# A change to a kernel

A Trainium2 kernel in Tile for eight cores. Each change is traced through the code before it is run; then its result is given, and at the end why.

## The inputs

From the reference program:

~~~python
kernel_name = 'mk_flamingo_gated_d1_seqx_r2_3cc987'
~~~

The reference program's inputs, by name, type and shape, before any split over the cores:

~~~text
x: bfloat16 [8, 512, 1024]
ctx_2048: bfloat16 [8, 512, 1024]
g_xattn: bfloat16 [1]
g_ffn: bfloat16 [1]
L0_xattn_time_decay: bfloat16 [1024]
L0_xattn_time_first: bfloat16 [1024]
L0_ffn_w1: bfloat16 [4096, 1024]
L0_ffn_b1: bfloat16 [4096]
L0_ffn_w2: bfloat16 [1024, 4096]
L0_ffn_b2: bfloat16 [1024]
~~~

## The kernel

This version passes the check below.

~~~python
import math
from contextlib import ExitStack
from concourse import bass, mybir
from concourse.libnrt import PhysicalAddress, get_dma_mask_from_physical, logical_to_physical_core_id
from concourse.masks import make_identity
F = mybir.dt.float32
FR = mybir.dt.float32r
B = mybir.dt.bfloat16
H = mybir.dt.float16
ACT = mybir.ActivationFunctionType
OP = mybir.AluOpType
AX = mybir.AxisListType.X
ENG = mybir.EngineType
EIGHT = ("core_a", "core_b", "hbm")
GROUPS = [list(range(8))]
MAGIC = 1536.0
QMAX = 127.0
C28 = 28.0 * math.log(2.0)
NEG = -1.0e30
def input_shard_spec():
    return {
        "x": (EIGHT, None, None),
        "ctx_2048": (EIGHT, None, None),
        "L0_ffn_w1": (EIGHT, None),
        "L0_ffn_w2": (EIGHT, None),
    }
def kernel(tc, ins, outs):
    nc = tc.nc
    with nc.allow_low_precision(reason="float32r, fp16 and bf16 intermediates"):
        with tc.manual_schedule(engines={ENG.PE, ENG.DVE, ENG.Activation}):
            _body(tc, nc, ins, outs[0])
def _body(tc, nc, ins, out):
    v, s, g, pe, sy = nc.vector, nc.scalar, nc.gpsimd, nc.tensor, nc.sync
    x_in, c_in = ins["x"][0], ins["ctx_2048"][0]
    w1_in, w2_in = ins["L0_ffn_w1"], ins["L0_ffn_w2"]
    with ExitStack() as st:
        P = st.enter_context(tc.sbuf_pool(name="persist", bufs=1))
        PB = st.enter_context(tc.sbuf_pool(name="pb", bufs=2))
        PS = st.enter_context(tc.psum_pool(name="ps", bufs=2))
        def bank(shape, dt, name, tag):
            return PS.tile(shape, dt, name=name, tag=tag)
        st1 = ExitStack()
        S1 = st1.enter_context(tc.sbuf_pool(name="s1", bufs=1, side="right"))
        R1 = st1.enter_context(tc.sbuf_pool(name="r1", bufs=2, side="right"))
        x = S1.tile([128, 4, 1024], B, name="x")
        ctx = S1.tile([128, 4, 1024], B, name="ctx")
        w1x = P.tile([128, 6, 1024], B, name="w1", tag="W1_3")
        w1 = w1x[:, 0:4]
        nD = w1x[:, 4:6].rearrange("p a (b f) -> p (a b) f", f=512)
        w2 = P.tile([128, 4096], B, name="w2")
        pack = P.tile([48, 128], B, name="pack")
        gb = P.tile([128, 2], B, name="gb")
        b2b = P.tile([128, 1024], B, name="b2b")
        for a in (0, 2, 1, 3):
            sy.dma_start(out=x[:, a, :], in_=x_in[a * 128 : (a + 1) * 128, :])
        sy.dma_start(out=gb[:, 0:1], in_=ins["g_xattn"][:].partition_broadcast(128))
        sy.dma_start(out=gb[:, 1:2], in_=ins["g_ffn"][:].partition_broadcast(128))
        sy.dma_start(out=pack[0:32, :], in_=ins["L0_ffn_b1"].rearrange("(a p) -> a p", p=128))
        sy.dma_start(out=pack[32:40, :], in_=ins["L0_xattn_time_decay"].rearrange("(a p) -> a p", p=128))
        sy.dma_start(out=pack[40:48, :], in_=ins["L0_xattn_time_first"].rearrange("(a p) -> a p", p=128))
        sy.dma_start(out=w1[:, 0, :], in_=w1_in[0:128, :])
        sy.dma_start(out=ctx[:], in_=c_in.rearrange("(a p) c -> p a c", p=128))
        sy.dma_start(out=w1[:, 1:4, :], in_=w1_in[128:512, :].rearrange("(a p) c -> p a c", p=128))
        own = (sy.partition_id() // 4) * 2048
        sy.dma_start(out=w2[:, 0:2048], in_=w2_in[:, bass.ds(own, 2048)])
        sy.dma_start(out=w2[:, 2048:4096], in_=w2_in[:, bass.ds(2048 - own, 2048)])
        sy.dma_start(out=b2b[:], in_=ins["L0_ffn_b2"][:].partition_broadcast(128))
        idf = P.tile([128, 128], F, name="idf")
        make_identity(nc, idf[:])
        onf = P.tile([128, 128], F, name="onf")
        g.memset(onf[:], 1.0)
        cst = P.tile([128, 4], F, name="cst")
        g.memset(cst[:, 0:1], MAGIC)
        g.memset(cst[:, 1:2], -0.5)
        g.memset(cst[:, 2:3], -MAGIC)
        g.memset(cst[:, 3:4], 2 * MAGIC)
        idb = P.tile([128, 128], B, name="idb")
        idh = P.tile([128, 128], H, name="idh")
        idn = P.tile([128, 128], H, name="idn")
        idr = P.tile([128, 128], FR, name="idr")
        onr = S1.tile([128, 128], FR, name="onr")
        mnr = S1.tile([128, 128], FR, name="mnr")
        mnb = S1.tile([128, 128], B, name="mnb")
        wrm = S1.tile([128, 512], B, name="wrm")
        v.tensor_copy(idb[:], idf[:])
        v.tensor_copy(idr[:], idf[:])
        v.tensor_copy(idh[:], idf[:])
        v.tensor_scalar(idn[:], idf[:], -1.0, None, OP.mult)
        v.tensor_copy(onr[:], onf[:])
        v.tensor_scalar(mnr[:], onf[:], 1.0 / 1024, None, OP.mult)
        v.tensor_scalar(mnb[:], onf[:], 1.0 / 1024, None, OP.mult)
        v.memset(wrm[:], 0.0)
        dif = S1.tile([128, 129], B, name="dif")
        g.memset(dif[:], 0.0)
        g.affine_select(out=dif[:], in_=dif[:], compare_op=OP.not_equal, fill=1.0, base=0,
                        pattern=[[-1, 129]], channel_multiplier=1)
        g.affine_select(out=dif[:], in_=dif[:], compare_op=OP.not_equal, fill=-1.0, base=1,
                        pattern=[[-1, 129]], channel_multiplier=1)
        S = S1.tile([128, 8, 513], F, name="S")
        g.memset(S[:, :, 0:1], NEG)
        gg = S1.tile([128, 4, 513], F, name="gg")
        g.memset(gg[:, :, 0:1], 0.0)
        def warm(n, tag, after=False, src=wrm):
            if after:
                v.memset(wrm[:, 0:2], 0.0)
            wp = bank([128, 512], F, "wp", tag)
            for i in range(n):
                pe.matmul(wp[:], idb[:], src[:, 0:512], start=True, stop=True, skip_group_check=True)
        th = P.tile([128, 2], F, name="th")
        ngr = S1.tile([128, 128], FR, name="ngr")
        gih = S1.tile([128, 128], H, name="gih")
        s.preload_act_table_set("sigmoid_and_others")
        prm = P.tile([128, 48], F, name="prm")
        b1c, uc = prm[:, 0:32], prm[:, 40:48]
        wc = P.tile([128, 8], F, name="wc")
        ew = P.tile([128, 8], F, name="ew")
        stats = S1.tile([128, 4, 2, 6], F, name="stats")
        mv = S1.tile([128, 4, 2], F, name="mv")
        rs = S1.tile([128, 4], F, name="rs")
        nm = S1.tile([128, 4], F, name="nm")
        xn = S1.tile([128, 4, 1024], FR, name="xn")
        ve = S1.tile([128, 4], F, name="ve")
        def bn(a):
            for j in range(2):
                v.bn_stats(stats[:, a, j, :], x[:, a, j * 512 : (j + 1) * 512])
            v.bn_aggr(mv[:, a, :], stats[:, a].rearrange("p j c -> p (j c)"))
            v.tensor_scalar(ve[:, a : a + 1], mv[:, a, 1:2], 0.0, 1e-5, OP.max, OP.add)
        def rstd(a, n):
            s.activation(rs[:, a : a + n], ve[:, a : a + n], ACT.Ln)
            s.activation(rs[:, a : a + n], rs[:, a : a + n], ACT.Exp, scale=-0.5)
        def nmean(eng, a, n=1):
            eng.scalar_tensor_tensor(nm[:, a : a + n], mv[:, a : a + n, 0], -1.0, rs[:, a : a + n], OP.mult, OP.mult)
        s.activation(xn[:, 2], x[:, 2], ACT.Identity, accum_out=stats[:, 2, 0, 0:1])
        s.activation(xn[:, 2], x[:, 2], ACT.Square, accum_out=stats[:, 2, 0, 1:2])
        bn(0)
        g.tensor_tensor(rs[:, 0:1], ve[:, 0:1], cst[:, 1:2], OP.pow)
        g.tensor_scalar(nm[:, 0:1], mv[:, 0, 0:1], rs[:, 0:1], -1.0, OP.mult, OP.mult)
        g.tensor_scalar(xn[:, 0], x[:, 0], rs[:, 0:1], nm[:, 0:1], OP.mult, OP.add)
        s.activation(th[:], gb[:], ACT.Tanh)
        s.preload_act_table_set("natural_log_exp_and_others")
        bn(1)
        rstd(1, 1)
        v.tensor_scalar(mv[:, 2, 0:1], stats[:, 2, 0, 0:1], 1.0 / 1024, None, OP.mult)
        v.bn_stats(stats[:, 3, 0, :], x[:, 3, 0:512])
        v.tensor_tensor(stats[:, 2, 0, 2:3], mv[:, 2, 0:1], mv[:, 2, 0:1], OP.mult)
        v.bn_stats(stats[:, 3, 1, :], x[:, 3, 512:1024])
        v.scalar_tensor_tensor(mv[:, 2, 1:2], stats[:, 2, 0, 1:2], 1.0 / 1024, stats[:, 2, 0, 2:3], OP.mult, OP.subtract)
        v.bn_aggr(mv[:, 3, :], stats[:, 3].rearrange("p j c -> p (j c)"))
        g.tensor_scalar(nm[:, 1:2], mv[:, 1, 0:1], rs[:, 1:2], -1.0, OP.mult, OP.mult)
        g.tensor_scalar(xn[:, 1], x[:, 1], rs[:, 1:2], nm[:, 1:2], OP.mult, OP.add)
        v.tensor_scalar(ve[:, 2:4], mv[:, 2:4, 1], 0.0, 1e-5, OP.max, OP.add)
        rstd(2, 2)
        pk = bank([128, 48], B, "pk", "st")
        pe.transpose(pk[:], pack[:], idb[0:48, 0:48])
        v.tensor_copy(prm[:], pk[:])
        nmean(v, 2)
        s.activation(xn[:, 2, 0:640], x[:, 2, 0:640], ACT.Identity, bias=nm[:, 2:3], scale=rs[:, 2:3])
        v.tensor_scalar(xn[:, 3], x[:, 3], mv[:, 3, 0:1], rs[:, 3:4], OP.subtract, OP.mult)
        v.tensor_scalar(xn[:, 2, 640:1024], x[:, 2, 640:1024], mv[:, 2, 0:1], rs[:, 2:3], OP.subtract, OP.mult)
        s.activation(wc[:], prm[:, 32:40], ACT.Exp)
        s.activation(ew[:], wc[:], ACT.Exp, scale=-1.0)
        sw = P.tile([128, 4, 2], F, name="sw")
        W1 = [P.tile([128, 8, 8, 128], B, name=f"W1_{a}") for a in range(2)]
        W1 += [P.tile([128, 8, 8, 128], B, name="W1_2"), None]
        sw1a = P.tile([128, 4, 8, 1], F, name="sw1a")
        wq = {}
        def w1_scale(a):
            v.tensor_reduce(sw[:, a, 0:1], w1[:, a, :], AX, OP.max, apply_absolute_value=True)
            v.tensor_scalar(sw[:, a, 0:1], sw[:, a, 0:1], 1.0 / QMAX, 1e-8, OP.mult, OP.max)
            v.reciprocal(sw[:, a, 1:2], sw[:, a, 0:1])
            wq[a] = q = PB.tile([128, 1024], H, name="q")
            g.tensor_scalar(q[:], w1[:, a], sw[:, a, 1:2], MAGIC, OP.mult, OP.add)
        def q_clamp(a):
            v.tensor_scalar(wq[a][:], wq[a][:], MAGIC - QMAX, MAGIC + QMAX, OP.max, OP.min)
        def w1_tr(a, tags):
            q = wq[a]
            ps = [bank([128, 4, 128], F, "tp", tag) for tag in tags]
            for h in range(2):
                single = h == a % 2
                for k in range(4):
                    halves = (h,) if single else (0, 1)
                    for x in halves:
                        pe.matmul(ps[h][:, k], q[:, x * 512 + k * 128 : x * 512 + k * 128 + 128],
                                  idh[:] if single and h == 0 else idn[:],
                                  start=(k == 0 and x == halves[0]), stop=(k == 3 and x == halves[-1]),
                                  skip_group_check=True)
            wq[a] = ps
        def w1_evac(a, act, wt, h):
            cols, offs = ((2, 3), (-MAGIC, 2 * MAGIC)) if a % 2 == 0 else ((3, 0), (2 * MAGIC, MAGIC))
            dst, src = wt[:, 4 * h : 4 * h + 4], wq[a][h][:]
            if act:
                s.activation(dst, src, ACT.Identity, bias=cst[:, cols[h] : cols[h] + 1])
            else:
                v.tensor_scalar(dst, src, offs[h], None, OP.add)
        def q_tr(a, tag):
            tp = bank([128, 8, 128], H, "tp", tag)
            for k in range(8):
                pe.transpose(tp[:, k], wq[a][:, k * 128 : (k + 1) * 128], idh[:])
            wq[a] = tp
        def gather(*parts):
            outs = [dst for dst, src in parts]
            with tc.collective(replica_groups=GROUPS, shared_outs=outs, sems=1) as cc:
                i = 0
                for dst, src in parts:
                    i += cc.remote_dma_broadcast_einops(dst, src, remote_sem=cc.sems[0], repeat="R p f -> S p R f")
                cc.wait_inc(cc.sems[0], i, acquire=outs)
        class Gather:
            def __init__(self, *outs):
                self.outs, self.inc = list(outs), 0
                self.block = tc.collective(replica_groups=GROUPS, shared_outs=self.outs, sems=1)
                self.cc = self.block.__enter__()
            def send(self, dst, src):
                self.inc += self.cc.remote_dma_broadcast_einops(dst, src, remote_sem=self.cc.sems[0],
                                                                repeat="R p f -> S p R f")
            def done(self):
                self.cc.wait_inc(self.cc.sems[0], self.inc, acquire=self.outs)
                self.block.__exit__(None, None, None)
        def q_evac(a, act=False):
            wt = PB.tile([128, 8, 128], B, name="wt")
            if act:
                s.activation(wt[:], wq.pop(a)[:], ACT.Identity, bias=cst[:, 2:3])
            else:
                v.tensor_scalar(wt[:], wq.pop(a)[:], MAGIC, None, OP.subtract)
            return wt
        def W1flat(a):
            return W1[a][:].rearrange("p r k f -> p r (k f)")
        def w1_parts(a, wt):
            return (sw1a[:, a], sw[:, a, 0:1]), (W1flat(a), wt[:].rearrange("p k f -> p (k f)"))
        def emit_k(ps, c, more):
            for a in range(4):
                pe.matmul(ps[:, a * 128 : (a + 1) * 128], xn[:, a, c * 128 : (c + 1) * 128], idr[:],
                          start=(a == 0), stop=(a == 3 and not more), skip_group_check=True)
        nkm = S1.tile([128, 8], F, name="nkm")
        nbs = S1.tile([128, 8], F, name="nbs")
        bg = S1.tile([128, 8], F, name="bg")
        eks, kps = {}, {}
        def kmat(c):
            kps[c] = kp = bank([128, 512], F, "kp", ("k", "k", "st")[c % 3])
            emit_k(kp, c, False)
        def kview(c):
            return xn[:, :, c * 128 : (c + 1) * 128]
        def km(c):
            kp = kps.pop(c)
            v.tensor_reduce(nkm[:, c : c + 1], kp[:], AX, OP.max, negate=True)
            ek = R1.tile([128, 512], F, name="ek", bufs=4)
            s.activation(ek[:], kp[:], ACT.Exp, bias=nkm[:, c : c + 1])
            s.copy(kview(c).bitcast(F), kp[:].rearrange("p (a f) -> p a f", a=4))
            eks[c] = ek
        def sscan(c):
            v.tensor_tensor_scan(S[:, c, 1:513], ew[:, c : c + 1].to_broadcast([128, 512]), eks.pop(c)[:], 0.0,
                                 OP.mult, OP.add)
        def ln(c):
            s.activation(S[:, c, 1:513], S[:, c, 1:513], ACT.Ln, scale=float(2.0**28))
        sss, dvs, xps, dps, pps, sqs, stat, es = {}, {}, {}, {}, {}, {}, {}, {}
        x1 = P.tile([128, 8, 512], FR, name="x1")
        def dpm(c):
            g.tensor_tensor(kview(c).bitcast(F), kview(c).bitcast(F),
                            S[:, c, 0:512].rearrange("p (a f) -> p a f", a=4), OP.subtract)
        def gates(c):
            dp = kview(c).bitcast(F)
            gc = gg[:, c % 4, 1:513].rearrange("p (a f) -> p a f", a=4)
            s.activation(gc, dp, ACT.Sigmoid, bias=bg[:, c : c + 1], scale=-1.0)
            sss[c] = R1.tile([128, 512], F, name="ss", bufs=4)
            s.activation(sss[c][:].rearrange("p (a f) -> p a f", a=4), dp, ACT.Sigmoid, bias=nbs[:, c : c + 1], scale=-1.0)
        def dvm(c):
            dvs[c] = dv = bank([128, 512], F, "dv", "dv")
            for a in range(4):
                n = 129 if a < 3 else 128
                pe.matmul(dv[:, a * 128 : a * 128 + n], ctx[:, a, c * 128 : (c + 1) * 128], dif[:, 0:n],
                          start=(a == 0), stop=(a == 3), skip_group_check=True)
        def xpm(c):
            xps[c] = xp = bank([128, 512], F, "xp", ("xp", "xp", "k", "k")[c % 4])
            n = 0
            for a in range(4):
                for lhs, rhs in ((x, idb), (ctx, gih)):
                    pe.matmul(xp[:, a * 128 : (a + 1) * 128], lhs[:, a, c * 128 : (c + 1) * 128], rhs[:],
                              start=(n == 0), stop=False, skip_group_check=True)
                    n += 1
        def escan(c):
            es[c] = e = R1.tile([128, 512], F, name="e", bufs=3)
            v.tensor_tensor_scan(e[:], gg[:, c % 4, 0:512], dvs.pop(c)[:], 0.0, OP.mult, OP.add)
        def ppm(c):
            pps[c] = pp = R1.tile([128, 512], FR, name="pp")
            eng = g if c in POOL_PP else v
            eng.tensor_tensor(pp[:], es.pop(c)[:], sss.pop(c)[:], OP.mult)
        def xfm(c):
            pe.matmul(xps[c][:], ngr[:], pps.pop(c)[:], start=False, stop=True, skip_group_check=True)
        def x1c(c):
            xp = xps.pop(c)
            sqs[c] = sq = R1.tile([128, 512], B, name="sq", bufs=4)
            s.copy(x1[:, c], xp[:])
            if c in (4, 5, 7):
                s.activation(sq[:], xp[:], ACT.Square)
            elif c == 6:
                v.tensor_tensor(sq[:], x1[:, c].bitcast(F), x1[:, c].bitcast(F), OP.mult)
            else:
                g.tensor_tensor(sq[:], x1[:, c].bitcast(F), x1[:, c].bitcast(F), OP.mult)
        def stats2(c):
            if c == 0:
                stat[0] = bank([128, 512], F, "sm", "st")
                stat[1] = bank([128, 512], F, "sq_ps", "st")
            pe.matmul(stat[0][:], mnr[:], x1[:, c], start=(c == 0), stop=(c == 7), skip_group_check=True)
            pe.matmul(stat[1][:], mnb[:], sqs.pop(c)[:], start=(c == 0), stop=(c == 7), skip_group_check=True)
        POOL_PP = (2, 5)
        v.tensor_scalar(gih[:], idf[:], th[:, 0:1], None, OP.mult)
        v.tensor_scalar(ngr[:], idf[:], th[:, 0:1], -1.0, OP.mult, OP.mult)
        kmat(0)
        kmat(1)
        kmat(2)
        for c in range(8):
            km(c)
            if c + 3 < 8:
                kmat(c + 3)
            if c >= 1:
                sscan(c - 1)
                ln(c - 1)
                dpm(c - 1)
            if c == 2:
                xpm(0)
                dvm(0)
            if c == 3:
                xpm(1)
                dvm(1)
            if c == 6:
                warm(3, "st", True)
        warm(3, "st", True)
        sscan(7)
        ln(7)
        v.scalar_tensor_tensor(nbs[:], uc, C28, nkm[:], OP.add, OP.add)
        v.scalar_tensor_tensor(bg[:], wc[:], C28, nkm[:], OP.add, OP.add)
        v.tensor_scalar(nbs[:], nbs[:], -1.0, None, OP.mult)
        v.tensor_scalar(bg[:], bg[:], -1.0, None, OP.mult)
        warm(8, "st", True)
        w1_scale(0)
        s.preload_act_table_set("sigmoid_and_others")
        dpm(7)
        for i in range(9):
            if i < 8:
                gates(i)
            if 3 <= i < 8:
                x1c(i - 3)
            if i < 8:
                escan(i)
            if 1 <= i < 7:
                dvm(i + 1)
                xpm(i + 1)
            if i in (4, 5):
                stats2(i - 4)
            if i == 7:
                w1_tr(0, ("dv", "dv"))
            if 1 <= i < 9:
                ppm(i - 1)
                xfm(i - 1)
            if i == 1:
                q_clamp(0)
            if i >= 6:
                stats2(i - 4)
        ZT = ("xp", "xp", "dv", "dv", "k", "st", "k", "st")
        zs = {}
        def z_a(c):
            zs[c] = zp = bank([128, 512], F, "zp", ZT[c])
            pe.matmul(zp[:], idr[:], x1[:, c], start=True, stop=False, skip_group_check=True)
        x1c(5)
        wt0 = PB.tile([128, 8, 128], B, name="wt")
        w1_evac(0, False, wt0, 0)
        x1c(6)
        x1c(7)
        w1_evac(0, False, wt0, 1)
        gather(*w1_parts(0, wt0))
        w1_scale(1)
        for c in (5, 6, 7):
            stats2(c)
        z_a(0)
        z_a(1)
        z_a(2)
        z_a(4)
        rst = S1.tile([128, 512], F, name="rst")
        m2 = R1.tile([128, 512], F, name="m2", tag="e", bufs=3)
        nmr = S1.tile([1, 512], FR, name="nmr")
        s.activation(m2[:], stat[0][:], ACT.Square)
        s.preload_act_table_set("natural_log_exp_and_others")
        v.tensor_tensor(rst[:], stat[1][:], m2[:], OP.subtract)
        v.tensor_scalar(rst[:], rst[:], 0.0, 1e-5, OP.max, OP.add)
        v.tensor_scalar(nmr[:], stat[0][0:1, :], -1.0, None, OP.mult)
        q_clamp(1)
        am = S1.tile([128, 8], F, name="am")
        xh = S1.tile([128, 8, 512], F, name="xh", tag="S")
        azs = {}
        def absz(c):
            if c == 3 or c >= 5:
                z_a(c)
            pe.matmul(zs[c][:], onr[0:1, :], nmr[:], start=False, stop=True, skip_group_check=True)
            azs[c] = az = R1.tile([128, 512], F, name="az", tag="ek", bufs=4)
            s.activation(az[:], zs[c][:], ACT.Abs)
        s.activation(rst[:], rst[:], ACT.Ln)
        s.activation(rst[:], rst[:], ACT.Exp, scale=-0.5)
        absz(0)
        absz(1)
        for c in range(8):
            if c >= 2:
                absz(c)
            az = azs.pop(c)
            v.tensor_tensor_reduce(az[:], az[:], rst[:], 1.0, 0.0, OP.mult, OP.max, am[:, c : c + 1])
        z0 = R1.tile([128, 512], F, name="z0", tag="e", bufs=3)
        s.copy(z0[:], zs[4][:])
        zc = {4: z0}
        for c in (7, 6, 5):
            zc[c] = R1.tile([128, 512], F, name="zc", tag="ss", bufs=4)
            s.copy(zc[c][:], zs[c][:])
            g.tensor_tensor(xh[:, c], zc[c][:], rst[:], OP.mult)
        g.tensor_tensor(xh[:, 4], zc[4][:], rst[:], OP.mult)
        def scale_send(cols, name, tag):
            loc = P.tile([128, 1], F, name=name + "l")
            v.tensor_reduce(loc[:], cols, AX, OP.max)
            bp = bank([128, 128], F, "bp", tag)
            pe.matmul(bp[:], loc[:].to_broadcast([128, 128]), idf[:], start=True, stop=True)
            v.tensor_reduce(loc[:], bp[:], AX, OP.max)
            al = P.tile([128, 8, 1], F, name=name + "a")
            gather((al[:], loc[:]))
            return al
        def scale_recv(al, name):
            sc = P.tile([128, 2], F, name=name + "s")
            v.tensor_reduce(sc[:, 0:1], al[:].rearrange("p r f -> p (r f)"), AX, OP.max)
            v.tensor_scalar(sc[:, 0:1], sc[:, 0:1], 1.0 / QMAX, 1e-8, OP.mult, OP.max)
            v.reciprocal(sc[:, 1:2], sc[:, 0:1])
            return sc
        def xhm(c):
            v.tensor_tensor(xh[:, c], zc.get(c, zs[c])[:], rst[:], OP.mult)
        s.preload_act_table_set("gelu_and_others")
        al = scale_send(am[:], "gx", "k")
        w1_tr(1, ("st", "st"))
        warm(6, "k")
        for c in (3, 2):
            zc[c] = R1.tile([128, 512], F, name="zc", tag="ek", bufs=4)
            s.copy(zc[c][:], zs[c][:])
            g.tensor_tensor(xh[:, c], zc[c][:], rst[:], OP.mult)
        xhm(0)
        wt1 = PB.tile([128, 8, 128], B, name="wt")
        w1_evac(1, False, wt1, 0)
        w1_evac(1, True, wt1, 1)
        gather(*w1_parts(1, wt1))
        warm(4, "k")
        sx = scale_recv(al, "gx")
        xq = P.tile([128, 8, 512], B, name="xq")
        ssc = P.tile([128, 2, 4, 8], F, name="ssc")
        def xq_a(eng, c, n):
            t = R1.tile([128, 2, 512], H, name="xq16", tag="ss", bufs=4)[:, 0:n]
            if eng is s:
                s.activation(t, xh[:, c : c + n], ACT.Identity, bias=cst[:, 0:1], scale=sx[:, 1:2])
            else:
                eng.tensor_scalar(t, xh[:, c : c + n], sx[:, 1:2], MAGIC, OP.mult, OP.add)
            return t, c, n
        def xq_b(t, c, n):
            v.tensor_scalar(t, t, MAGIC - QMAX, MAGIC + QMAX, OP.max, OP.min)
        def xq_c(t, c, n):
            v.tensor_scalar(xq[:, c : c + n], t, MAGIC, None, OP.subtract)
        def xq_d(k, t):
            v.tensor_tensor(nD[:, k], xq[:, k + 4], xq[:, k], OP.subtract)
        a7 = xq_a(v, 7, 1)
        a6 = xq_a(s, 6, 1)
        xq_b(*a7)
        xq_c(*a7)
        a4 = xq_a(s, 4, 1)
        xq_b(*a6)
        xq_c(*a6)
        a5 = xq_a(s, 5, 1)
        xhm(1)
        xq_b(*a4)
        xq_c(*a4)
        a0 = xq_a(v, 0, 1)
        a1 = xq_a(s, 1, 1)
        xq_b(*a5)
        xq_c(*a5)
        a3 = xq_a(s, 3, 1)
        a2 = xq_a(s, 2, 1)
        for t in (a0, a1, a3, a2):
            xq_b(*t)
            xq_c(*t)
            xq_d(t[1], t)
        st1.close()
        S2 = st.enter_context(tc.sbuf_pool(name="s2", bufs=1, side="right"))
        R2 = st.enter_context(tc.sbuf_pool(name="r2", bufs=2, side="right"))
        HT = [S2.tile([128, 8, 512], F, name="h0")]
        hm = P.tile([128, 33], F, name="hm")
        HT.append(W1[0][:].rearrange("p r k f -> p r (k f)").bitcast(F))
        TAGS = ("k", "dv", "xp", "st")
        sw2 = P.tile([128, 6], F, name="sw2")
        frow = S2.tile([128, 8, 128], F, name="frow")
        WD = S2.tile([128, 2, 8, 8, 128], B, name="WD", tag="WD")
        WX = S2.tile([128, 2, 8, 8, 128], B, name="WX")
        xb = [S2.tile([128, 1024], B, name=f"xb{a}") for a in range(3)]
        def w2_part(a):
            v.tensor_reduce(sw2[:, a : a + 1], w2[:, a * 1024 : (a + 1) * 1024], AX, OP.max, apply_absolute_value=True)
        def w2_scale():
            v.tensor_reduce(sw2[:, 4:5], sw2[:, 0:4], AX, OP.max)
            v.tensor_scalar(sw2[:, 4:5], sw2[:, 4:5], 1.0 / QMAX, 1e-8, OP.mult, OP.max)
            v.reciprocal(sw2[:, 5:6], sw2[:, 4:5])
        rows = {}
        def w2_dg():
            rows[0] = dg = P.tile([128, 128], F, name="dg", tag="dg")
            v.tensor_scalar(dg[:], idf[:], sw2[:, 4:5], None, OP.mult)
        def w2_row(tag):
            rows[1] = bp = bank([128, 128], F, "bp", tag)
            pe.matmul(bp[:], onf[:], rows[0][:], start=True, stop=True)
        def w2_row2():
            row = P.tile([128, 128], F, name="row", tag="dg")
            v.tensor_copy(row[:], rows[1][:])
            rows[2] = row
        def w2_q(a):
            wq[4 + a] = q = PB.tile([128, 1024], H, name="q")
            s.activation(q[:], w2[:, a * 1024 : (a + 1) * 1024], ACT.Identity, bias=cst[:, 0:1], scale=sw2[:, 5:6])
        def w2_diff(c):
            v.tensor_tensor(wq[6 + c][:], wq[6 + c][:], wq[4 + c][:], OP.subtract)
        def w2_send(a):
            if a < 2:
                wt, dst = q_evac(4 + a, a == 0), WD[:, a]
            else:
                wt, dst = PB.tile([128, 8, 128], B, name="wt"), WX[:, a - 2]
                s.copy(wt[:], wq.pop(4 + a)[:])
            return dst.rearrange("p r k f -> p r (k f)"), wt[:].rearrange("p k f -> p (k f)")
        def b2s():
            v.tensor_scalar(b2b[:], b2b[:], th[:, 1:2], None, OP.mult)
        xt = {}
        def xbt(n, tag):
            a, j = n // 2, n % 2
            if len(xb) == a:
                xb.append(PB.tile([128, 1024], B, name=f"xb{a}", tag="q"))
            xt[n] = tp = bank([128, 4, 128], FR, "tpx", tag)
            for c in range(4):
                pe.transpose(tp[:, c], x1[:, j * 4 + c, a * 128 : (a + 1) * 128], idr[:])
        def xbc(n, dve=False):
            a, j = n // 2, n % 2
            dst, src = xb[a][:, j * 512 : (j + 1) * 512], xt.pop(n)[:].bitcast(F).rearrange("p c f -> p (c f)")
            if dve:
                v.tensor_copy(dst, src)
            else:
                s.copy(dst, src)
        nY1, Y6x, Y7x = (R2.tile([128, 4, 256], B, name="yx", tag="h16", bufs=3) for n in range(3))
        WS = WD[:, 1].rearrange("p r k f -> p (r k f)")
        nDc = WS[:, 0:2048].rearrange("p (k f) -> p k f", k=4)
        XS = [[WS[:, 2048 + (4 * b + n) * 512 : 2560 + (4 * b + n) * 512].rearrange("p (k f) -> p k f", k=4)
               for n in range(4)] for b in range(2)]
        pairs = [((0, n), (1, n)) for n in range(4, 8)] + [((1, n), (1, n + 2)) for n in range(2)]
        pairs += [((2, n), (3, n)) for n in range(8)]
        LAST = len(pairs) - 1
        def Bx(k, q):
            return xq[:, 4 * k : 4 * k + 4, q * 256 : (q + 1) * 256]
        def scales(a):
            v.tensor_scalar(ssc[:, 0, a], sw1a[:, a, :, 0], sx[:, 0:1], None, OP.mult)
            v.tensor_scalar(ssc[:, 1, a], sw1a[:, a, :, 0], sx[:, 0:1], -1.0, OP.mult, OP.mult)
        def Ax(a, r, h):
            return W1[a][:, r, 4 * h : 4 * h + 4]
        def A00(p):
            (a, r), _ = pairs[p]
            return XS[p % 2][3] if a == 1 else Ax(a, r, 0)
        def nS0(p):
            (a, r), _ = pairs[p]
            return Ax(a, r, 0 if a == 1 else 1)
        ps0 = [bank([128, 512], F, "mm", TAGS[r]) for r in range(4)]
        for n, k in enumerate((7, 6, 4, 5, 0, 1, 3, 2)):
            for r in range(4):
                pe.matmul(ps0[r][:], W1[0][:, r, k, :], (nD if k < 4 else xq)[:, k, :], start=(n == 0), stop=(n == 7))
        def gelu0(r):
            s.activation(HT[0][:, r], ps0[r][:], ACT.Gelu, bias=b1c[:, r * 4 : r * 4 + 1], scale=ssc[:, 1, 0, r : r + 1])
        b01, b10 = {}, {}
        def half_mm(ps, lhs, rhs, start, stop):
            for k in range(4):
                pe.matmul(ps[:], lhs[:, k, :], rhs[:, k, :], start=start and k == 0, stop=stop and k == 3,
                          skip_group_check=True)
        def hquad(t, q):
            return HT[t[0]][:, t[1], q * 256 : (q + 1) * 256]
        def hgelu(t, q, src, neg):
            a, r = t
            it = r * 4 + a
            s.activation(hquad(t, q), src, ACT.Gelu, bias=b1c[:, it : it + 1], scale=ssc[:, neg, a, r : r + 1])
        def pair_x(p, eng=g):
            (a, r), (b, q) = pairs[p]
            x1_, x6_, x7_, a00 = XS[p % 2]
            if a == 1:
                v.tensor_tensor(a00, Ax(a, r, 1), Ax(a, r, 0), OP.subtract)
            eng.tensor_tensor(x1_, Ax(b, q, 1), A00(p), OP.subtract)
            eng.tensor_tensor(x6_, x1_, Ax(b, q, 0), OP.subtract)
            eng.tensor_tensor(x7_, x1_, nS0(p), OP.subtract)
        def pair_a(p):
            t0, t1 = pairs[p]
            b01[p] = bank([128, 256], F, "mm", "k")
            b10[p] = bank([128, 256], F, "mm", "dv")
            b11 = bank([128, 256], F, "mm", "xp")
            d = nD if p < 2 else nDc
            half_mm(b01[p], A00(p), d[:, :, 256:512], True, False)
            half_mm(b10[p], Ax(*t1, 1), d[:, :, 0:256], True, False)
            half_mm(b11, XS[p % 2][0], nY1, True, True)
            e = hquad(t0, 0)
            s.copy(e, b01[p][:])
            v.tensor_tensor(e, e, b10[p][:], OP.add)
            v.tensor_tensor(e, b11[:], e, OP.subtract)
        def pair_b(p):
            t0, t1 = pairs[p]
            half_mm(b01[p], nS0(p), Bx(1, 1), False, False)
            half_mm(b10[p], Ax(*t1, 0), Bx(0, 0), False, False)
            hgelu(t0, 1, b01[p][:], 1)
            hgelu(t1, 0, b10[p][:], 1)
        def pair_c(p):
            t0, t1 = pairs[p]
            half_mm(b10[p], XS[p % 2][1], Y6x, False, True)
            half_mm(b01[p], XS[p % 2][2], Y7x, False, True)
            e = hquad(t0, 0)
            v.tensor_tensor(hquad(t1, 1), e, b10.pop(p)[:], OP.add)
            v.tensor_tensor(e, e, b01.pop(p)[:], OP.add)
        def pair_gelu(p):
            t0, t1 = pairs[p]
            hgelu(t1, 1, hquad(t1, 1), 0)
            hgelu(t0, 0, hquad(t0, 0), 0)
        def hmax(col, src):
            v.tensor_reduce(hm[:, col : col + 1], src, AX, OP.max, apply_absolute_value=True)
        def pair_max(p):
            (a, r), (b, q) = pairs[p]
            hmax(5 + 2 * p, HT[b][:, q])
            hmax(4 + 2 * p, HT[a][:, r])
        G = {}
        def w1_first():
            W1[3] = P.tile([128, 8, 8, 128], B, name="W1_3", tag="W1_3")
            G[0] = Gather(sw1a[:, 2], W1flat(2), sw1a[:, 3], W1flat(3))
        def w1_more(a):
            wt = PB.tile([128, 8, 128], B, name="wt")
            for h in range(2):
                w1_evac(a, True, wt, h)
            for part in w1_parts(a, wt):
                G[0].send(*part)
        def w2_first():
            G[1] = Gather(frow[:], *(x[:, n].rearrange("p r k f -> p r (k f)") for x, n in ((WD, 0), (WX, 0), (WX, 1))))
        pside = {
            0: lambda: (w1_tr(2, ("st", "st")), q_clamp(3), w1_first(), w1_more(2)),
            1: lambda: (w1_tr(3, ("st", "st")), w1_more(3), w2_part(0)),
            2: lambda: w2_part(1),
            3: lambda: (w2_part(2), G[0].done()),
            4: lambda: (w2_part(3), scales(2), scales(3), w2_scale(), w2_dg()),
            5: lambda: (w2_row("st"), w2_q(0), w2_q(2), q_clamp(4)),
            6: lambda: (w2_row2(), q_clamp(6), w2_diff(0), q_tr(4, "st"), w2_first(), G[1].send(*w2_send(0))),
            7: lambda: (q_tr(6, "st"), G[1].send(frow[:], rows[2][:]), G[1].send(*w2_send(2))),
            8: lambda: (w2_q(3), b2s()),
            9: lambda: (w2_q(1), q_clamp(7)),
            10: lambda: (q_clamp(5), w2_diff(1), q_tr(7, "st")),
            11: lambda: G[1].send(*w2_send(3)),
            LAST: lambda: G[1].done(),
        }
        scales(0)
        s.copy(nDc, nD)
        g.tensor_tensor(Y7x[:], Bx(1, 0), Bx(1, 1), OP.add)
        g.tensor_tensor(Y6x[:], Bx(0, 0), Bx(0, 1), OP.add)
        w1_scale(2)
        v.scalar_tensor_tensor(nY1[:], Bx(0, 0), -1.0, Bx(1, 1), OP.mult, OP.subtract)
        pair_x(0, v)
        pair_x(1)
        gelu0(0)
        gelu0(1)
        pair_a(0)
        scales(1)
        q_clamp(2)
        gelu0(2)
        gelu0(3)
        pair_b(0)
        w1_scale(3)
        for n in range(4):
            hmax(n, HT[0][:, n])
        for p in range(LAST + 1):
            if p < LAST:
                if p == 5:
                    HT.append(P.tile([128, 8, 512], F, name="h2", tag="W1_1"))
                    HT.append(W1[2][:].rearrange("p r k f -> p r (k f)").bitcast(F))
                pair_a(p + 1)
            else:
                hmax(30, hquad(pairs[p][0], 1))
                for n in range(4):
                    xbt(n, TAGS[(1 + n) % 4])
            if p:
                pair_gelu(p - 1)
            pair_c(p)
            if p + 2 <= LAST:
                pair_x(p + 2, v if p == 4 else g)
            if p < LAST:
                pair_b(p + 1)
            if p:
                pair_max(p - 1)
            if p in pside:
                pside[p]()
        pair_gelu(LAST)
        for n in range(4):
            xbc(n)
        hmax(31, HT[3][:, 7])
        hmax(32, HT[2][:, 7, 0:256])
        warm(3, "st", src=b2b)
        al2 = scale_send(hm[:], "gh", "k")
        for n in range(4, 8):
            xbt(n, TAGS[(1 + n) % 4])
            xbc(n, n == 7)
        q_tr(5, "st")
        gather(w2_send(1))
        warm(4, "st", src=b2b)
        sh = scale_recv(al2, "gh")
        V = [HT[a][:].bitcast(B).rearrange("p r (t f) -> p r t f", t=2) for a in range(4)]
        EE = P.tile([128, 4, 4, 128], F, name="EE", tag="w2")
        E = [EE[:, n] for n in range(4)]
        X1 = P.tile([128, 2, 4, 8, 128], B, name="X1", tag="x1")
        pieces = [(0, 512, 512), (1, 512, 512), (2, 0, 512), (3, 0, 512)]
        pieces += [(a, c, 256) for a in (2, 3) for c in (512, 768)] + [(a, c, 256) for a in (0, 1) for c in (0, 256)]
        own_out, evs = {}, {}
        def ev_tile(pool, tag, ns):
            e = pool.tile([128, 8 * sum(pieces[n][2] for n in ns)], B, name="ev", tag=tag)
            at = 0
            for n in ns:
                w = pieces[n][2]
                own_out[n] = e[:, at : at + w]
                evs[n] = e[:, at + w : at + 8 * w].rearrange("p (r f) -> p r f", r=7)
                at += 8 * w
        def A(a, t, k):
            return V[a][:, k * 4 : k * 4 + 4, t, 0:256]
        def Y5(a):
            return V[a][:, 0:4, 0, 256:512]
        def Y2(a):
            return V[a][:, 0:4, 1, 256:512]
        def Y1(a):
            return V[a][:, 4:8, 0, 256:512]
        h16 = {}
        def qa(eng, a, t, k, r0=0, n=4):
            src = HT[a][:, k * 4 + r0 : k * 4 + r0 + n, t * 256 : (t + 1) * 256]
            h16[a, t, k, r0] = d = R2.tile([128, 4, 256], H, name="h16", bufs=3)[:, 0:n]
            if eng is s:
                s.activation(d, src, ACT.Identity, bias=cst[:, 0:1], scale=sh[:, 1:2])
            else:
                v.tensor_scalar(d, src, sh[:, 1:2], MAGIC, OP.mult, OP.add)
        def qb(a, t, k, r0=0, n=4):
            d = h16[a, t, k, r0]
            v.tensor_scalar(d, d, MAGIC - QMAX, MAGIC + QMAX, OP.max, OP.min)
        def qc(a, t, k, r0=0, n=4):
            v.tensor_scalar(A(a, t, k)[:, r0 : r0 + n], h16.pop((a, t, k, r0)), MAGIC, None, OP.subtract)
        KK = [(a, rr) for a in range(4) for rr in range(4)]
        def step(ps, lhs, rhs, j, a, rr, start, stop, cols=slice(0, 4)):
            it = rr * 4 + a
            pe.matmul(ps[:], lhs(a)[:, rr, j * 128 : (j + 1) * 128], rhs(it // 8)[:, cols, it % 8, :],
                      start=start, stop=stop, skip_group_check=True)
        def product(pss, lhs, rhs, start=True, stop=True, js=(0, 1), cols=slice(0, 4), inter=False):
            seq = [(j, kk) for kk in KK for j in js] if inter else [(j, kk) for j in js for kk in KK]
            for j, (a, rr) in seq:
                step(pss[j], lhs, rhs, j, a, rr, start and (a, rr) == (0, 0), stop and (a, rr) == (3, 3), cols)
        def r4(ps):
            return ps[:].rearrange("p (r f) -> p r f", f=128)
        def fin(n, ps, add=None):
            a, h0, w = pieces[n]
            nb, b0 = w // 128, h0 // 128
            fr = frow[:, b0 : b0 + nb, :]
            tmp = PB.tile([128, 4, 128], F, name="tmp", tag="wt")[:, 0:nb]
            o = own_out[n].rearrange("p (r f) -> p r f", f=128)
            xr = xb[a][:, h0 : h0 + w].rearrange("p (r f) -> p r f", f=128)
            if add is not None:
                v.tensor_tensor(tmp, r4(ps), add, OP.add)
                v.tensor_tensor(tmp, tmp, fr, OP.mult)
            else:
                v.tensor_tensor(tmp, r4(ps), fr, OP.mult)
            v.tensor_tensor(o, tmp, xr, OP.add)
        def to_root(cc, sems, ns, first):
            for arm in tc.SwitchCoreId([ENG.Pool, ENG.SP], n=256):
                me = arm.logical % 8
                top = logical_to_physical_core_id(arm.logical - me, arm.node_id_4, trn_type="TRN2")
                if me:
                    pa = PhysicalAddress.from_phys(top, node_id=arm.node_id_4)
                    mask = get_dma_mask_from_physical(int(arm) % 128, top)
                    for n, sem in zip(ns, sems):
                        cc.remote_dma(evs[n][:, me - 1, :], own_out[n], remote_sem=sem,
                                      pid=pa.pnc, routing_id=pa.rid, dma_engine_mask=mask)
                else:
                    if first:
                        cc.wait_entry_barrier(synchronizes=[evs[ns[0]]])
                    senders = [logical_to_physical_core_id(arm.logical + r, arm.node_id_4, trn_type="TRN2")
                               for r in range(1, 8)]
                    total = sum(bin(get_dma_mask_from_physical(p, top)).count("1") for p in senders)
                    for n, sem in zip(ns, sems):
                        a, h0, w = pieces[n]
                        rows = slice(a * 128, (a + 1) * 128)
                        sy.dma_start(out=out[0, rows, h0 : h0 + w], in_=own_out[n])
                        cc.wait_inc(sem, total, acquire=[evs[n]])
                        sy.dma_start(out=out[1:8, rows, h0 : h0 + w].rearrange("r p c -> p r c"), in_=evs[n])
        def pair(tag):
            return [bank([128, 512], F, "mm", tag) for j in range(2)]
        v.memset(X1[:, :, :, 0, 0:1], 0.0)
        for n in range(8):
            g.tensor_tensor(X1[:, n // 4, n % 4], WD[:, n // 4, n % 4], WD[:, n // 4, 4 + n % 4], OP.add)
        qa(v, 0, 0, 0, 0, 1)
        qa(s, 0, 0, 0, 1, 1)
        qb(0, 0, 0, 0, 1)
        qa(s, 0, 0, 0, 2, 2)
        qc(0, 0, 0, 0, 1)
        qb(0, 0, 0, 1, 1)
        qc(0, 0, 0, 1, 1)
        for r0, n in ((2, 2),):
            qb(0, 0, 0, r0, n)
            qc(0, 0, 0, r0, n)
        frow2 = frow[:].rearrange("p r f -> p (r f)")
        for a, r0, n in ((1, 0, 2), (1, 2, 2), (2, 0, 4), (3, 0, 4)):
            qa(s, a, 0, 0, r0, n)
            qb(a, 0, 0, r0, n)
            qc(a, 0, 0, r0, n)
        c3 = pair("k")
        product(c3, lambda a: A(a, 0, 0), lambda c: WX[:, c, 4:8], stop=False, inter=True)
        v.tensor_scalar(frow2, frow2, th[:, 1:2], sh[:, 0:1], OP.mult, OP.mult)
        for a in range(4):
            qa(s, a, 1, 1)
            qb(a, 1, 1)
            qc(a, 1, 1)
        for j in range(2):
            s.copy(E[j], r4(c3[j]))
        c4 = pair("dv")
        product(c4, lambda a: A(a, 1, 1), lambda c: WX[:, c, 0:4], stop=False)
        for n in range(8):
            c, q = n // 4, n % 4
            g.tensor_tensor(WX[:, c, 4 + q], WX[:, c, 4 + q], X1[:, c, q], OP.add)
        for a in range(4):
            v.tensor_tensor(xb[a][:], xb[a][:], b2b[:], OP.add)
            qa(s, a, 0, 1)
            qb(a, 0, 1)
            qc(a, 0, 1)
            v.tensor_tensor(Y5(a), A(a, 0, 0), A(a, 0, 1), OP.add)
        for j in range(2):
            v.tensor_tensor(E[j], E[j], r4(c4[j]), OP.add)
        product(c3, Y5, lambda c: WD[:, c, 4:8], start=False)
        for a in range(4):
            qa(s, a, 1, 0)
            qb(a, 1, 0)
            qc(a, 1, 0)
            v.tensor_tensor(Y2(a), A(a, 1, 0), A(a, 1, 1), OP.add)
        for a in range(4):
            v.tensor_tensor(Y1(a), A(a, 0, 0), A(a, 1, 1), OP.add)
        product(c4, Y2, lambda c: WD[:, c, 0:4], start=False)
        ev_tile(P, "W1_3", (0, 1))
        for j in range(2):
            fin(j, c3[j])
            v.tensor_tensor(E[2 + j], E[j], r4(c3[j]), OP.subtract)
        with tc.collective(replica_groups=GROUPS, shared_outs=[evs[0], evs[1]], sems=3) as cc:
            passed = cc.remote_sem_update_broadcast(cc.sems[2]).ins
            to_root(cc, cc.sems[:2], range(2), False)
            cc.wait_inc(cc.sems[2], passed.remote_sem_inc(), acquire=[evs[0]])
        for n in range(4):
            g.tensor_tensor(WX[:, 0, n], WX[:, 0, n], X1[:, 0, n], OP.add)
        for a in range(4):
            v.tensor_tensor(A(a, 1, 0), A(a, 1, 0), A(a, 0, 0), OP.subtract)
        for a in range(4):
            v.tensor_tensor(A(a, 0, 1), A(a, 0, 1), A(a, 1, 1), OP.subtract)
        c1 = [bank([128, 256], F, "mm", tag) for tag in ("xp", "xp", "st", "st")]
        for n in range(4):
            product({n // 2: c1[n]}, Y1, lambda c: X1[:, c], stop=False, js=(n // 2,),
                    cols=slice(n % 2 * 2, n % 2 * 2 + 2))
        ev_tile(S2, "WD", range(2, 8))
        ev_tile(P, "W1_3", range(8, 12))
        def add1(n):
            e = E[2 + n // 2][:, n % 2 * 2 : n % 2 * 2 + 2]
            v.tensor_tensor(e, e, r4(c1[n]), OP.add)
        fin(2, c4[0])
        add1(0)
        add1(1)
        v.tensor_tensor(E[0], E[0], r4(c4[0]), OP.subtract)
        fin(3, c4[1])
        v.tensor_tensor(E[1], E[1], r4(c4[1]), OP.subtract)
        for n in range(2):
            v.tensor_tensor(WX[:, 1, n], WX[:, 1, n], X1[:, 1, n], OP.add)
        add1(2)
        for n in range(2, 4):
            v.tensor_tensor(WX[:, 1, n], WX[:, 1, n], X1[:, 1, n], OP.add)
        add1(3)
        def scaled(n, a, c):
            v.tensor_tensor(E[n], E[n], frow[:, c : c + 4, :], OP.mult)
            v.tensor_tensor(E[n], E[n], xb[a][:, c * 128 : c * 128 + 512].rearrange("p (r f) -> p r f", f=128), OP.add)
        def half(n, b0, ps, e):
            c = pieces[n][1] // 128
            tmp = PB.tile([128, 4, 128], F, name="tmp", tag="wt")[:, 0:2]
            v.tensor_tensor(tmp, ps, frow[:, c : c + 2, :], OP.mult)
            v.tensor_tensor(own_out[n].rearrange("p (r f) -> p r f", f=128), tmp, e[:, b0 : b0 + 2], OP.add)
        with tc.collective(replica_groups=GROUPS, shared_outs=[evs[n] for n in range(2, 12)], sems=10) as cc:
            to_root(cc, cc.sems[0:2], (2, 3), True)
            scaled(0, 2, 4)
            scaled(1, 3, 4)
            for n in range(4, 8):
                j, b0 = (n - 4) // 2, n % 2 * 2
                product({j: c1[n - 4]}, lambda a: A(a, 1, 0), lambda c: WX[:, c, 4:8], start=False, js=(j,),
                        cols=slice(b0, b0 + 2))
                half(n, b0, r4(c1[n - 4]), E[j])
                if b0:
                    scaled(2 + j, j, 0)
                to_root(cc, cc.sems[n - 2 : n - 1], (n,), False)
            for n in range(8, 12):
                j, b0 = (n - 8) // 2, n % 2 * 2
                ps = bank([128, 256], F, "mm", "k" if n < 10 else "dv")
                product({j: ps}, lambda a: A(a, 0, 1), lambda c: WX[:, c, 0:4], js=(j,), cols=slice(b0, b0 + 2))
                half(n, b0, r4(ps), E[2 + j])
                to_root(cc, cc.sems[n - 2 : n - 1], (n,), False)
~~~

## The check

Each version is built for the chip and then run in the instruction-level simulator with its race detector on. The run must end, and the outputs must be finite and agree with the reference within bounds. A version can fail by a data race, a semaphore race, a deadlock, NaN or inf, wrong values, a read of memory that it has not written, or a refusal by the build. The simulator fills memory that was never written with NaN and refuses most reads of bytes that still belong to an earlier tile. Tile gives a tile its slot at its first write; tiles of one tag take their slots in the order in which the code first writes them, while other ready work may be reordered; a deadlock over slots is found when the kernel is built.

## Change 1, to the kernel above

~~~diff
--- before.py
+++ after.py
@@ -168,8 +168,11 @@
             v.tensor_reduce(sw[:, a, 0:1], w1[:, a, :], AX, OP.max, apply_absolute_value=True)
             v.tensor_scalar(sw[:, a, 0:1], sw[:, a, 0:1], 1.0 / QMAX, 1e-8, OP.mult, OP.max)
             v.reciprocal(sw[:, a, 1:2], sw[:, a, 0:1])
+            if a < 2:
+                w1_q(a, g)
+        def w1_q(a, eng):
             wq[a] = q = PB.tile([128, 1024], H, name="q")
-            g.tensor_scalar(q[:], w1[:, a], sw[:, a, 1:2], MAGIC, OP.mult, OP.add)
+            eng.tensor_scalar(q[:], w1[:, a], sw[:, a, 1:2], MAGIC, OP.mult, OP.add)
         def q_clamp(a):
             v.tensor_scalar(wq[a][:], wq[a][:], MAGIC - QMAX, MAGIC + QMAX, OP.max, OP.min)
         def w1_tr(a, tags):
@@ -508,7 +511,8 @@
             rows[2] = row
         def w2_q(a):
             wq[4 + a] = q = PB.tile([128, 1024], H, name="q")
-            s.activation(q[:], w2[:, a * 1024 : (a + 1) * 1024], ACT.Identity, bias=cst[:, 0:1], scale=sw2[:, 5:6])
+            v.tensor_scalar(q[:], w2[:, a * 1024 : (a + 1) * 1024], sw2[:, 5:6], MAGIC, OP.mult, OP.add)
+            q_clamp(4 + a)
         def w2_diff(c):
             v.tensor_tensor(wq[6 + c][:], wq[6 + c][:], wq[4 + c][:], OP.subtract)
         def w2_send(a):
@@ -535,7 +539,7 @@
                 v.tensor_copy(dst, src)
             else:
                 s.copy(dst, src)
-        nY1, Y6x, Y7x = (R2.tile([128, 4, 256], B, name="yx", tag="h16", bufs=3) for n in range(3))
+        Y1x, Y6x, Y7x = (R2.tile([128, 4, 256], B, name="yx", tag="h16", bufs=3) for n in range(3))
         WS = WD[:, 1].rearrange("p r k f -> p (r k f)")
         nDc = WS[:, 0:2048].rearrange("p (k f) -> p k f", k=4)
         XS = [[WS[:, 2048 + (4 * b + n) * 512 : 2560 + (4 * b + n) * 512].rearrange("p (k f) -> p k f", k=4)
@@ -589,11 +593,11 @@
             d = nD if p < 2 else nDc
             half_mm(b01[p], A00(p), d[:, :, 256:512], True, False)
             half_mm(b10[p], Ax(*t1, 1), d[:, :, 0:256], True, False)
-            half_mm(b11, XS[p % 2][0], nY1, True, True)
+            half_mm(b11, XS[p % 2][0], Y1x, True, True)
             e = hquad(t0, 0)
             s.copy(e, b01[p][:])
             v.tensor_tensor(e, e, b10[p][:], OP.add)
-            v.tensor_tensor(e, b11[:], e, OP.subtract)
+            v.tensor_tensor(e, e, b11[:], OP.add)
         def pair_b(p):
             t0, t1 = pairs[p]
             half_mm(b01[p], nS0(p), Bx(1, 1), False, False)
@@ -605,8 +609,8 @@
             half_mm(b10[p], XS[p % 2][1], Y6x, False, True)
             half_mm(b01[p], XS[p % 2][2], Y7x, False, True)
             e = hquad(t0, 0)
-            v.tensor_tensor(hquad(t1, 1), e, b10.pop(p)[:], OP.add)
-            v.tensor_tensor(e, e, b01.pop(p)[:], OP.add)
+            v.tensor_tensor(hquad(t1, 1), b10.pop(p)[:], e, OP.subtract)
+            v.tensor_tensor(e, b01.pop(p)[:], e, OP.subtract)
         def pair_gelu(p):
             t0, t1 = pairs[p]
             hgelu(t1, 1, hquad(t1, 1), 0)
@@ -630,45 +634,50 @@
         def w2_first():
             G[1] = Gather(frow[:], *(x[:, n].rearrange("p r k f -> p r (k f)") for x, n in ((WD, 0), (WX, 0), (WX, 1))))
         pside = {
-            0: lambda: (w1_tr(2, ("st", "st")), q_clamp(3), w1_first(), w1_more(2)),
-            1: lambda: (w1_tr(3, ("st", "st")), w1_more(3), w2_part(0)),
-            2: lambda: w2_part(1),
-            3: lambda: (w2_part(2), G[0].done()),
-            4: lambda: (w2_part(3), scales(2), scales(3), w2_scale(), w2_dg()),
-            5: lambda: (w2_row("st"), w2_q(0), w2_q(2), q_clamp(4)),
-            6: lambda: (w2_row2(), q_clamp(6), w2_diff(0), q_tr(4, "st"), w2_first(), G[1].send(*w2_send(0))),
-            7: lambda: (q_tr(6, "st"), G[1].send(frow[:], rows[2][:]), G[1].send(*w2_send(2))),
-            8: lambda: (w2_q(3), b2s()),
-            9: lambda: (w2_q(1), q_clamp(7)),
-            10: lambda: (q_clamp(5), w2_diff(1), q_tr(7, "st")),
+            0: lambda: (w1_tr(3, ("st", "st")), w1_more(3), hmax(0, HT[0][:, 0])),
+            1: lambda: (hmax(1, HT[0][:, 1]), w2_part(0)),
+            2: lambda: (hmax(2, HT[0][:, 2]), w2_part(1)),
+            3: lambda: (hmax(3, HT[0][:, 3]), w2_part(2), G[0].done()),
+            4: lambda: (w2_part(3), w2_scale()),
+            5: lambda: (w2_q(0), w2_dg(), scales(2), scales(3)),
+            6: lambda: (w2_q(2), w2_diff(0), w2_row("st"), q_tr(4, "st")),
+            7: lambda: (w2_first(), G[1].send(*w2_send(0)), q_tr(6, "st"), w2_row2()),
+            8: lambda: (G[1].send(frow[:], rows[2][:]), G[1].send(*w2_send(2)), w2_q(3)),
+            9: lambda: (w2_q(1), w2_diff(1)),
+            10: lambda: (q_tr(7, "st"), b2s()),
             11: lambda: G[1].send(*w2_send(3)),
             LAST: lambda: G[1].done(),
         }
         scales(0)
-        s.copy(nDc, nD)
-        g.tensor_tensor(Y7x[:], Bx(1, 0), Bx(1, 1), OP.add)
         g.tensor_tensor(Y6x[:], Bx(0, 0), Bx(0, 1), OP.add)
         w1_scale(2)
-        v.scalar_tensor_tensor(nY1[:], Bx(0, 0), -1.0, Bx(1, 1), OP.mult, OP.subtract)
+        v.tensor_tensor(Y1x[:], Bx(0, 0), Bx(1, 1), OP.add)
+        w1_q(2, v)
+        q_clamp(2)
         pair_x(0, v)
         pair_x(1)
         gelu0(0)
+        pair_a(0)
+        v.tensor_tensor(Y7x[:], Bx(1, 0), Bx(1, 1), OP.add)
+        scales(1)
         gelu0(1)
-        pair_a(0)
-        scales(1)
-        q_clamp(2)
-        gelu0(2)
         gelu0(3)
         pair_b(0)
+        gelu0(2)
+        w1_tr(2, ("st", "st"))
         w1_scale(3)
-        for n in range(4):
-            hmax(n, HT[0][:, n])
+        w1_q(3, v)
+        q_clamp(3)
+        v.tensor_copy(nDc, nD)
         for p in range(LAST + 1):
             if p < LAST:
                 if p == 5:
                     HT.append(P.tile([128, 8, 512], F, name="h2", tag="W1_1"))
                     HT.append(W1[2][:].rearrange("p r k f -> p r (k f)").bitcast(F))
                 pair_a(p + 1)
+                if p == 0:
+                    w1_first()
+                    w1_more(2)
             else:
                 hmax(30, hquad(pairs[p][0], 1))
                 for n in range(4):
~~~

### Trace

1. The diff, hunk by hunk.
   - `w1_scale` is split. `w1_q(a, eng)` now allocates tag "q" (PB, 2 slots) and runs on Pool for a < 2 or on VectorE when called directly.
   - `w2_q` moves from ScalarE to VectorE and includes its clamp.
   - `nY1` becomes `Y1x` (tag "h16", 3 slots). The signs change in `pair_a` and `pair_c`.
   - `pside` is rescheduled: `w1_tr`, `hmax(0..3)`, `scales(2)`, `scales(3)`, `w2_row`, `w2_row2`, `q_tr`, `w2_first` and the sends. Banks "st", tags "dg", "q", "wt" and the tile `ssc` are touched.
   - The prologue is reordered: `gelu0`, `Y7x`, `w1_tr(2)`, `w1_q(2, v)`, `w1_q(3, v)`, and the `nDc` copy, which goes from ScalarE to VectorE.
   - `w1_first` and `w1_more(2)` move to directly after `pair_a(1)` in trip p = 0.

2. `w1_q`. The name is defined after `w1_scale` but before the first call, so the closure resolves. `v.tensor_scalar(q, w1[:, a], sw[:, a, 1:2], MAGIC, mult, add)` has one SBUF tensor, an fp32 pointer scalar and an immediate, and its fp16 output goes to SBUF. That is legal on VectorE.
   Are the "q" slots free in time? Through the end of the loop the order is q0, q1, q2, q3, q4, q6, q7, q5, alternating two slots.
   - q2 needs `w1_tr(0)` and q3 needs `w1_tr(1)`; both are before the prologue.
   - q4 (trip 5) needs `w1_tr(2)` in the prologue, and q6 (trip 6) needs `w1_tr(3)` in trip 0.
   - q7 (trip 8) needs `q_tr(4)` in trip 6, and q5 (trip 9) needs `q_tr(6)` in trip 7.
   Each release precedes its need.

3. `w2_q` with its clamp. Does the difference see clamped data? `w2_q(0)` runs in trip 5, then `w2_q(2), w2_diff(0)` in trip 6. `w2_q(3)` runs in trip 8, then `w2_q(1), w2_diff(1)` in trip 9. All four are clamped before the subtraction, and `q_tr(4)` replaces `wq[4]` only after the difference. Closed by `q_clamp(4 + a)` inside `w2_q`.

4. The sign change. Let S = b01 + b10 and T = X1·(B00 + B11).
   - Before: b11 = -T, and `e` = b11 - S = -(T + S). The results were e + b10 and e + b01.
   - After: e' = S + T = -e. The results are b10 - e' and b01 - e', which are equal to those.
   Each `tensor_tensor` has one PSUM input, as the Trainium skill's PSUM page requires of VectorE (at most one tensor input from PSUM). `Y1x` reaches ±254 in integers, exact in bf16. `Y1x` is written before `pair_a(0)`, `Y6x` and `Y7x` before `pair_c(0)`. Closed.

5. Prologue banks. `ps0` holds one slot each of "k", "dv", "xp" and "st". `pair_a(0)` takes the other slots of "k", "dv" and "xp". `w1_tr(2, ("st", "st"))` takes the free "st" slot and then that of `ps0[3]`, released by `gelu0(3)`. That call is earlier on ScalarE and needs no later PE work. `pair_a(1)` needs a free "xp" slot: that of `b11` in `pair_a(0)`, released by its last add on VectorE, or that of `ps0[2]`, released by `gelu0(2)`. On ScalarE `gelu0(2)` comes right after the `hgelu` calls of `pair_b(0)`, whose matmuls precede `pair_a(1)` on PE. No cycle.

6. `w1_first` in trip 0. `W1[3]` takes tag "W1_3" from `w1x`, whose last readers are `w1_q(3, v)`, the `nDc` copy and the nD matmuls of `pair_a(0)` and `pair_a(1)`. From `pair_a(2)` on, `d = nD if p < 2 else nDc` selects the copy. All those readers are traced before `w1_first()`. Then `w1_tr(3)` in `pside[0]` needs the "st" banks emptied by `w1_more(2)`, which precedes it on ScalarE. Closed.

7. "st" banks in trips 6 to 11. From a slot sX: `w2_row` takes sX, `q_tr(4)` takes sY, `q_tr(6)` takes whichever of the two is free first.
   `q_tr(6)` is written before `w2_row2()` in the code, yet may take the bank that `w2_row2` reads. Is that a cycle? The copy is on VectorE and `q_tr(6)` on PE; no VectorE operation between them depends on `q_tr(6)`. The copy's destination `row` needs `dg` released, whose reader is the trip 6 matmul. So the copy can run while PE waits. It is tight, but no cycle follows from the printed lines. `q_tr(7)` in trip 10 can take the slot that `q_tr(6)` left, emptied by `w2_send(0)` or `w2_row2()` in trip 7.

8. `hmax(0..3)` move into `pside` 0 to 3. Rows 0 to 3 of `HT[0]` are written by `gelu0` and by no pair, since `pairs` uses (0, 4..7). Columns 0 to 3 of `hm` are read only by `scale_send(hm[:], ...)` after the loop. Closed.

9. `scales(2), scales(3)` move from `pside[4]` to `pside[5]`. Who writes `ssc[:, :, 2]` and `ssc[:, :, 3]` before their first read?
   The pair list by index: 0 to 3 are ((0, 4..7), (1, 4..7)); 4 and 5 are ((1, 0), (1, 2)) and ((1, 1), (1, 3)); 6 to 13 are ((2, n), (3, n)). So LAST = 13, and index 6 is the first with a = 2 or 3.
   The reader is `hgelu`, with `scale=ssc[:, neg, a, r : r + 1]`, called by `pair_b` and `pair_gelu`.
   - Trip p = 0: `pair_b(1)` reads a = 0 and a = 1, written by `scales(0)` and `scales(1)` in the prologue.
   - Trip p = 4: `pair_b(5)` reads a = 1 only. `pside[4]` is now `(w2_part(3), w2_scale())` and writes nothing to `ssc`.
   - Trip p = 5: the order is `pair_a(6)`, `pair_gelu(4)`, `pair_c(5)`, `pair_x(7)`, `pair_b(6)`, `pair_max(4)`, and last `pside[5]()`.
   `pair_b(6)` calls `hgelu((2, 0), 1, b01[6], 1)` and `hgelu((3, 0), 0, b10[6], 1)`. They read `ssc[:, 1, 2, 0:1]` and `ssc[:, 1, 3, 0:1]`.

10. Could another line have filled these columns? Writes to `ssc` are only the two in `scales(a)`, and the calls are `scales(0)`, `scales(1)` in the prologue and `scales(2)`, `scales(3)` in `pside[5]`. Could the scheduler lift the late write ahead? ScalarE and VectorE are under `manual_schedule`, and a write traced after a read of the same bytes is ordered behind it. So the read comes first on every schedule.
    `ssc` is a tile of `persist` with a tag of its own, and its slot is fixed by `scales(0)`. Its columns for a = 2 and 3 therefore hold never-written bytes, which the simulator fills with NaN. Later pairs (`pair_b(7)` on, and `pair_gelu(6)`) run after `pside[5]` and read valid scales.

11. Remaining places. The G[1] order (`w2_first`, `w2_send(0)`, row, `w2_send(2)`, then `w2_send(3)` and `done` at LAST) keeps every send inside the block, and the row is copied in trip 7 before its send in trip 8. `b2s()` in trip 10 still precedes the readers of `b2b`.

12. Weighing. The sign algebra, the slots and the collectives hold as far as the printed lines show; the tightest wait, in step 7, shows no cycle. The fault in step 9 is certain: in trip 5 two Gelu activations take as their scale columns of `ssc` that nothing has written. The unwritten read is met first; NaN in `HT[2]` and `HT[3]` would be its consequence if it were let through. The forecast is a read of memory never written.

Verdict before the run: it reads memory that it has not written, or goes out of bounds (chance of passing: 3 in 100).

### Result

The version read memory that it had not written, or went out of bounds.

~~~text
concourse.bass_interp.WorkerFailure: Worker process crashed during simulation: 1 (exit code 1), 2 (exit code 1), 3 (exit code 1), 4 (exit code 1), 5 (exit code 1), 6 (exit code 1), 7 (exit code 1), 8 (exit code 1)
Worker 1 raised RuntimeError: Attempt to read data for sbuf tensor ssc_739 (id: 115) accessed memory that's uninitialized
(The other workers' errors are in this exception's `raised`, and on stderr.)
~~~

## Trying a fix

Step 9 found this fault. The message's `ssc_739` is the tile `ssc`, and all eight workers fail: in trip 5 `pair_b(6)` reads its columns for a = 2 and 3 before `pside[5]` writes them. The repair must put `scales(2)` and `scales(3)` before that read; `pside[4]` follows `G[0].done()`.

~~~diff
--- before.py
+++ after.py
@@ -639,6 +639,6 @@
             2: lambda: (hmax(2, HT[0][:, 2]), w2_part(1)),
             3: lambda: (hmax(3, HT[0][:, 3]), w2_part(2), G[0].done()),
-            4: lambda: (w2_part(3), w2_scale()),
-            5: lambda: (w2_q(0), w2_dg(), scales(2), scales(3)),
+            4: lambda: (w2_part(3), scales(2), scales(3), w2_scale()),
+            5: lambda: (w2_q(0), w2_dg()),
             6: lambda: (w2_q(2), w2_diff(0), w2_row("st"), q_tr(4, "st")),
             7: lambda: (w2_first(), G[1].send(*w2_send(0)), q_tr(6, "st"), w2_row2()),
~~~

Both scale columns are now written at the end of trip 4, from `sw1a` columns whose gather was closed in trip 3, so `pair_b(6)` and `pair_gelu(6)` read finished values. No tile, bank or count is added. The remaining risk is a fault the crash hid; a deadlock over slots, at the "st" bank that `q_tr(6)` takes before `w2_row2()` is traced or at the moved `w1_first()`, is not one, since it would have been found when change 1 was built. The printed order shows no cycle in either, so a pass is likely. Chance of passing: 84 in 100.

The patched version was refused by the build.

~~~text
[INTERNAL_ERROR] [NCC_INLA001] Unhandled exception with message: === BIR verification failed ===
Reason: Instruction output is consumed by FP32r matmult I-237 but is not rounded to FP32r
Instruction: I-254
Opcode: TensorCopy
Instruction Source: (TensorCopy: I-254)Source Kernel "test_kernel:timed_kernel"File "kernel.py",line 250
~~~

### A second try, on top of the first

The message no longer names `ssc`; the build now refuses FP32r typing, which the first try did not touch. Counted from the hunk headers, line 250 is `s.copy(kview(c).bitcast(F), ...)` in `km`. It stores plain fp32 into `xn`, a tile of dtype `FR` whose chunks `emit_k` feeds to matmuls. I-254 is that copy and I-237 is likely one of those matmuls, numbered before it. The kernel and change 1 share these lines, so what made them matter here, likely the emitted order, is not shown. One repair is to leave `xn` only writers of its own dtype. The copied values came through `idr` from rounded `xn`, so an `FR` copy should keep them. `dpm` makes the same slip; its difference can replace `S[:, c, 0:512]`, which is read only there after `ln(c)`.

~~~diff
--- before.py
+++ after.py
@@ -248,5 +248,5 @@
             ek = R1.tile([128, 512], F, name="ek", bufs=4)
             s.activation(ek[:], kp[:], ACT.Exp, bias=nkm[:, c : c + 1])
-            s.copy(kview(c).bitcast(F), kp[:].rearrange("p (a f) -> p a f", a=4))
+            s.copy(kview(c), kp[:].rearrange("p (a f) -> p a f", a=4))
             eks[c] = ek
         def sscan(c):
@@ -258,8 +258,8 @@
         x1 = P.tile([128, 8, 512], FR, name="x1")
         def dpm(c):
-            g.tensor_tensor(kview(c).bitcast(F), kview(c).bitcast(F),
-                            S[:, c, 0:512].rearrange("p (a f) -> p a f", a=4), OP.subtract)
+            dp = S[:, c, 0:512].rearrange("p (a f) -> p a f", a=4)
+            g.tensor_tensor(dp, kview(c).bitcast(F), dp, OP.subtract)
         def gates(c):
-            dp = kview(c).bitcast(F)
+            dp = S[:, c, 0:512].rearrange("p (a f) -> p a f", a=4)
             gc = gg[:, c % 4, 1:513].rearrange("p (a f) -> p a f", a=4)
             s.activation(gc, dp, ACT.Sigmoid, bias=bg[:, c : c + 1], scale=-1.0)
~~~

After this every printed write to `xn` has dtype `FR`, so the named copy gives the verifier nothing to refuse. The difference stays full fp32 and no space is added. `S` now lives until the last `gates`, which still comes before the first write of `xh` on tag "S". The risks are a verifier objection that rests on something else, since the unchanged kernel carried the same lines, and another refusal behind this one. Chance of passing: 66 in 100.

The patched version passed the check.

The first try ended in the build's refusal, so its run does not show that the read of `ssc` is gone. The second try keeps its move of the two calls and passes, which bears out step 9. It also confirms that the build accepts `xn` with `FR` writers and that the outputs stay within bounds; it was not run on a chip. The patch cures the unwritten read and gives up only the later place of `scales(2), scales(3)`. The `km` hunk and the `dpm` and `gates` hunks were tested together, so neither is proven alone.

## Why change 1 failed

The check refuses most reads of SBUF that nothing has written, this read of a `scale` among them, and Tile orders a write traced after a read behind that read, so it could not help. In the first kernel `scales(2), scales(3)` stood in `pside[4]`, one trip before the look-ahead `pair_b(6)`.

The second rule is the build's, as its message puts it for this copy: an instruction output consumed by an FP32r matmul has to be rounded to FP32r. The first kernel passed with the same plain fp32 writes into `xn`, and no printed line shows what protected them there.

A chip would be harmed by the first fault: by the code's order, the Gelu would multiply by whatever bytes lay there, giving wrong hidden values (not run).

The trace in hindsight. Step 9 decided it, and step 10 closed the other writers rightly; the message's tile name confirms both. The pair indices, LAST = 13 and the trip order recount correctly.

Step 7 left its bank wait as tight on a PE and VectorE argument, and step 4 rested on algebra. The patched version keeps both orders and passes, so no deadlock over slots was found and the values agree with the reference. The trace did not foresee the refusal over FP32r, whose lines change 1 leaves alone.

To carry over. When per-stage side work is moved to a later entry of a software-pipelined loop, find the first trip whose look-ahead call (here `pair_b(p + 1)`) reads its result, and check that the entry runs before that call within the trip order.
